# Wait placement and step order in the software pipelines of a four-layer adjacency kernel

A Trainium2 kernel in raw Bass, reviewed for correctness before it was run.

## The reference

~~~python
import numpy as np
import jax
import jax.numpy as jnp
def _softmax(x, axis=-1):
    return jax.nn.softmax(x, axis=axis)
def _gelu(x):
    return jax.nn.gelu(x, approximate=True)
def _silu(x):
    return jax.nn.silu(x)
def _sigmoid(x):
    return jax.nn.sigmoid(x)
def _layernorm(x, axis=-1, eps=1e-05):
    m = jnp.mean(x, axis=axis, keepdims=True)
    v = jnp.var(x, axis=axis, keepdims=True)
    return (x - m) / jnp.sqrt(v + eps)
def _scatter_add(tgt, idx, src, axis=0):
    return tgt.at[idx].add(src)
def _segment_sum(src, seg, n):
    return jax.ops.segment_sum(src, seg, n)
kernel_name = 'mk_adj_preln_d4_adj_r2_645b92'
def setup_inputs(seed: int=0):
    np.random.seed(seed)
    _w = jnp.asarray
    def _rec_inputs():
        import jax
        import jax.numpy as jnp
        _gk = jax.random.key(seed)
        x = 7.22e-05 + 1 * jax.random.normal(jax.random.fold_in(_gk, 1), (64, 128, 128), jnp.float32)
        _a = jax.random.bernoulli(jax.random.fold_in(_gk, 2), 0.03125, (64, 128, 128))
        _a = jnp.logical_or(_a, jnp.eye(128, dtype=bool))
        _af = _a.astype(jnp.float32)
        _af = _af * jax.random.uniform(jax.random.fold_in(_gk, 3), (64, 128, 128), jnp.float32, 0.05, 1)
        adj = _af
        return (x, adj)
    x, adj = _rec_inputs()
    def _L0_gnn_setup():
        import jax, jax.numpy as jnp
        import numpy as np
        T, N, D = (8, 2048, 128)
        NUM_LAYERS = 1
        key = jax.random.key(seed)
        ks = jax.random.split(key, 8)
        s = 1.0 / np.sqrt(D)
        return {'x_seq': jax.random.normal(ks[0], (T, N, D), jnp.float32), 'A_seq': jax.random.uniform(ks[1], (T, N, N), jnp.float32), 'pool_p': jax.random.normal(ks[2], (D,), jnp.float32) * s, 'W_ih': jax.random.normal(ks[3], (3 * D, D), jnp.float32) * s, 'W_hh': jax.random.normal(ks[4], (3 * D, D), jnp.float32) * s, 'b_ih': jnp.zeros((3 * D,), jnp.float32), 'b_hh': jnp.zeros((3 * D,), jnp.float32), 'W0': jax.random.normal(ks[5], (NUM_LAYERS, D, D), jnp.float32) * s}
    _L0_gnn_all = _L0_gnn_setup()
    _L0_gnn_in = {k: v for k, v in _L0_gnn_all.items() if k in ('pool_p', 'W_ih', 'W_hh', 'b_ih', 'b_hh', 'W0')}
    del _L0_gnn_all
    def _L1_gnn_setup():
        import jax, jax.numpy as jnp
        import numpy as np
        B, N, D = (8, 256, 128)
        key = jax.random.key(seed)
        ks = jax.random.split(key, 10)
        s = 1.0 / np.sqrt(D)
        u = lambda k, shape: jax.random.uniform(k, shape, jnp.float32, -s, s)
        return {'h_e': jax.random.normal(ks[0], (B, N, D), jnp.float32), 'adj': jax.random.uniform(ks[1], (B, N, N), jnp.float32), 'W_ioux': u(ks[2], (2 * D, D)), 'b_ioux': u(ks[3], (2 * D,)), 'W_iouh': u(ks[4], (2 * D, D)), 'b_iouh': u(ks[5], (2 * D,)), 'W_coux': u(ks[6], (D, D)), 'b_coux': u(ks[7], (D,)), 'W_couh': u(ks[8], (D, D)), 'b_couh': u(ks[9], (D,))}
    _L1_gnn_all = _L1_gnn_setup()
    _L1_gnn_in = {k: v for k, v in _L1_gnn_all.items() if k in ('W_ioux', 'b_ioux', 'W_iouh', 'b_iouh', 'W_coux', 'b_coux', 'W_couh', 'b_couh')}
    del _L1_gnn_all
    def _L2_gnn_setup():
        import jax, jax.numpy as jnp
        import numpy as np
        D_IN = 128
        D_HID = 256
        key = jax.random.key(seed)
        k1, k2, k3, k4, k5, k6 = jax.random.split(key, 6)
        x = jax.random.normal(k1, (8, 2048, D_IN), dtype=jnp.float32)
        adj = jax.random.uniform(k2, (8, 2048, 2048), dtype=jnp.float32)
        s1 = 1.0 / np.sqrt(D_IN)
        s2 = 1.0 / np.sqrt(D_HID)
        W1 = jax.random.uniform(k3, (D_IN, D_HID), dtype=jnp.float32, minval=-s1, maxval=s1)
        b1 = jax.random.uniform(k4, (D_HID,), dtype=jnp.float32, minval=-s1, maxval=s1)
        W2 = jax.random.uniform(k5, (D_HID, D_IN), dtype=jnp.float32, minval=-s2, maxval=s2)
        b2 = jax.random.uniform(k6, (D_IN,), dtype=jnp.float32, minval=-s2, maxval=s2)
        eps = jnp.zeros((1,), dtype=jnp.float32)
        return {'x': x, 'adj': adj, 'eps': eps, 'W1': W1, 'b1': b1, 'W2': W2, 'b2': b2}
    _L2_gnn_all = _L2_gnn_setup()
    _L2_gnn_in = {k: v for k, v in _L2_gnn_all.items() if k in ('eps', 'W1', 'b1', 'W2', 'b2')}
    del _L2_gnn_all
    def _L3_gnn_setup():
        import jax, jax.numpy as jnp
        import numpy as np
        B, K, H = (32, 512, 128)
        LN_EPS = 1e-05
        def layer_norm(x, gamma, beta):
            mu = jnp.mean(x, axis=-1, keepdims=True)
            var = jnp.mean(jnp.square(x - mu), axis=-1, keepdims=True)
            return (x - mu) * jax.lax.rsqrt(var + LN_EPS) * gamma + beta
        key = jax.random.key(seed)
        k1, k2, k3, k4 = jax.random.split(key, 4)
        x = jax.random.normal(k1, (B, K, H), dtype=jnp.float32)
        adj = jax.random.uniform(k2, (B, K, K), dtype=jnp.float32)
        s = 1.0 / np.sqrt(H)
        W_rel = jax.random.normal(k3, (H, H), dtype=jnp.float32) * s
        b_rel = jnp.zeros((H,), dtype=jnp.float32)
        W_root = jax.random.normal(k4, (H, H), dtype=jnp.float32) * s
        ln_gamma = jnp.ones((H,), dtype=jnp.float32)
        ln_beta = jnp.zeros((H,), dtype=jnp.float32)
        return {'x': x, 'adj': adj, 'W_rel': W_rel, 'b_rel': b_rel, 'W_root': W_root, 'ln_gamma': ln_gamma, 'ln_beta': ln_beta}
    _L3_gnn_all = _L3_gnn_setup()
    _L3_gnn_in = {k: v for k, v in _L3_gnn_all.items() if k in ('W_rel', 'b_rel', 'W_root', 'ln_gamma', 'ln_beta')}
    del _L3_gnn_all
    return {'x': x, 'adj': adj, 'L0_gnn_pool_p': _L0_gnn_in['pool_p'], 'L0_gnn_W_ih': _L0_gnn_in['W_ih'], 'L0_gnn_W_hh': _L0_gnn_in['W_hh'], 'L0_gnn_b_ih': _L0_gnn_in['b_ih'], 'L0_gnn_b_hh': _L0_gnn_in['b_hh'], 'L0_gnn_W0': _L0_gnn_in['W0'], 'L1_gnn_W_ioux': _L1_gnn_in['W_ioux'], 'L1_gnn_b_ioux': _L1_gnn_in['b_ioux'], 'L1_gnn_W_iouh': _L1_gnn_in['W_iouh'], 'L1_gnn_b_iouh': _L1_gnn_in['b_iouh'], 'L1_gnn_W_coux': _L1_gnn_in['W_coux'], 'L1_gnn_b_coux': _L1_gnn_in['b_coux'], 'L1_gnn_W_couh': _L1_gnn_in['W_couh'], 'L1_gnn_b_couh': _L1_gnn_in['b_couh'], 'L2_gnn_eps': _L2_gnn_in['eps'], 'L2_gnn_W1': _L2_gnn_in['W1'], 'L2_gnn_b1': _L2_gnn_in['b1'], 'L2_gnn_W2': _L2_gnn_in['W2'], 'L2_gnn_b2': _L2_gnn_in['b2'], 'L3_gnn_W_rel': _L3_gnn_in['W_rel'], 'L3_gnn_b_rel': _L3_gnn_in['b_rel'], 'L3_gnn_W_root': _L3_gnn_in['W_root'], 'L3_gnn_ln_gamma': _L3_gnn_in['ln_gamma'], 'L3_gnn_ln_beta': _L3_gnn_in['ln_beta']}
def reference(x, adj, L0_gnn_pool_p, L0_gnn_W_ih, L0_gnn_W_hh, L0_gnn_b_ih, L0_gnn_b_hh, L0_gnn_W0, L1_gnn_W_ioux, L1_gnn_b_ioux, L1_gnn_W_iouh, L1_gnn_b_iouh, L1_gnn_W_coux, L1_gnn_b_coux, L1_gnn_W_couh, L1_gnn_b_couh, L2_gnn_eps, L2_gnn_W1, L2_gnn_b1, L2_gnn_W2, L2_gnn_b2, L3_gnn_W_rel, L3_gnn_b_rel, L3_gnn_W_root, L3_gnn_ln_gamma, L3_gnn_ln_beta):
    import jax
    import jax.numpy as jnp
    def _L0_gnn_ref(x_seq, A_seq, pool_p, W_ih, W_hh, b_ih, b_hh, W0):
        import jax, jax.numpy as jnp
        import numpy as np
        T, N, D = (8, 2048, 128)
        NUM_LAYERS = 1
        k = W0.shape[-1]
        p_norm = jnp.linalg.norm(pool_p)
        def gru_cell(h, xin):
            gi = xin @ W_ih.T + b_ih
            gh = h @ W_hh.T + b_hh
            i_r, i_z, i_n = jnp.split(gi, 3, axis=-1)
            h_r, h_z, h_n = jnp.split(gh, 3, axis=-1)
            r = jax.nn.sigmoid(i_r + h_r)
            z = jax.nn.sigmoid(i_z + h_z)
            n = jnp.tanh(i_n + r * h_n)
            return (1.0 - z) * n + z * h
        def step(W, inp):
            x, A = inp
            score = x @ pool_p / p_norm
            vals, idx = jax.lax.top_k(score, k)
            x_hat = x[idx] * jnp.tanh(vals)[:, None]
            W_new = gru_cell(W[-1], x_hat)[None]
            out = A @ (x @ W_new[-1])
            return (W_new, out)
        _, outs = jax.lax.scan(step, W0, (x_seq, A_seq))
        return outs
    def _L1_gnn_ref(h_e, adj, W_ioux, b_ioux, W_iouh, b_iouh, W_coux, b_coux, W_couh, b_couh):
        import jax, jax.numpy as jnp
        import numpy as np
        B, N, D = (8, 256, 128)
        n = h_e.shape[1]
        d = jnp.sum(adj, axis=-1)
        dinv = jnp.where(d != 0, 1.0 / jnp.where(d != 0, d, 1.0), 0.0)
        norm_adjT = jnp.swapaxes(adj, 1, 2) * dinv[:, :, None]
        def step(h, i):
            x = jnp.take(h_e, i, axis=1)
            row = jnp.take(norm_adjT, i, axis=1)
            x_par = jnp.einsum('bj,bjd->bd', row, h)
            iou = x @ W_ioux.T + b_ioux + x_par @ W_iouh.T + b_iouh
            r, z = jnp.split(iou, 2, axis=1)
            r, z = (jax.nn.sigmoid(r), jax.nn.sigmoid(z))
            hc = jnp.tanh(x @ W_coux.T + b_coux + x_par * r @ W_couh.T + b_couh)
            h_new = z * x_par + (1.0 - z) * hc
            h = jax.lax.dynamic_update_slice(h, h_new[:, None, :], (0, i, 0))
            return (h, None)
        h_out, _ = jax.lax.scan(step, h_e, jnp.arange(n))
        return h_out
    def _L2_gnn_ref(x, adj, eps, W1, b1, W2, b2):
        import jax, jax.numpy as jnp
        import numpy as np
        D_IN = 128
        D_HID = 256
        aggregated = jnp.einsum('bnm,bmd->bnd', adj, x)
        h = (1.0 + eps) * x + aggregated
        h = jax.nn.relu(h @ W1 + b1)
        return h @ W2 + b2
    def _L3_gnn_ref(x, adj, W_rel, b_rel, W_root, ln_gamma, ln_beta):
        import jax, jax.numpy as jnp
        import numpy as np
        B, K, H = (32, 512, 128)
        LN_EPS = 1e-05
        def layer_norm(x, gamma, beta):
            mu = jnp.mean(x, axis=-1, keepdims=True)
            var = jnp.mean(jnp.square(x - mu), axis=-1, keepdims=True)
            return (x - mu) * jax.lax.rsqrt(var + LN_EPS) * gamma + beta
        h = layer_norm(x, ln_gamma, ln_beta)
        agg = jnp.einsum('bij,bjh->bih', adj, h)
        conv = jnp.einsum('bkh,ho->bko', agg, W_rel) + b_rel + jnp.einsum('bkh,ho->bko', h, W_root)
        return x + jax.nn.relu(conv)
    h = jnp.maximum(_layernorm(x, axis=-1), 0.0)
    x = x + _L0_gnn_ref(h, adj, L0_gnn_pool_p, L0_gnn_W_ih, L0_gnn_W_hh, L0_gnn_b_ih, L0_gnn_b_hh, L0_gnn_W0)
    h = jnp.maximum(_layernorm(x, axis=-1), 0.0)
    x = x + _L1_gnn_ref(h, adj, L1_gnn_W_ioux, L1_gnn_b_ioux, L1_gnn_W_iouh, L1_gnn_b_iouh, L1_gnn_W_coux, L1_gnn_b_coux, L1_gnn_W_couh, L1_gnn_b_couh)
    h = jnp.maximum(_layernorm(x, axis=-1), 0.0)
    x = x + _L2_gnn_ref(h, adj, L2_gnn_eps, L2_gnn_W1, L2_gnn_b1, L2_gnn_W2, L2_gnn_b2)
    h = jnp.maximum(_layernorm(x, axis=-1), 0.0)
    x = x + _L3_gnn_ref(h, adj, L3_gnn_W_rel, L3_gnn_b_rel, L3_gnn_W_root, L3_gnn_ln_gamma, L3_gnn_ln_beta)
    return x
_drawn_inputs = setup_inputs
def setup_inputs(seed=0):
    import zlib
    import numpy as np
    out = dict(_drawn_inputs(seed))
    spreads = {'L0_gnn_b_ih': (0.0, 0.1),
     'L0_gnn_b_hh': (0.0, 0.1),
     'L3_gnn_b_rel': (0.0, 2.0),
     'L3_gnn_ln_gamma': (1.0, 0.6),
     'L3_gnn_ln_beta': (0.0, 0.8)}
    factors = {'L0_gnn_W0': 8.0,
     'L1_gnn_W_ioux': 8.0,
     'L1_gnn_b_ioux': 64.0,
     'L1_gnn_b_iouh': 64.0,
     'L1_gnn_W_coux': 3.992,
     'L1_gnn_b_coux': 64.0,
     'L1_gnn_W_couh': 7.927,
     'L1_gnn_b_couh': 47.941,
     'L2_gnn_W1': 2.736,
     'L2_gnn_b1': 62.8,
     'L2_gnn_b2': 33.754}
    for name, (base, spread) in spreads.items():
        noise = np.random.default_rng([zlib.crc32(name.encode()), seed]).standard_normal(out[name].shape)
        drawn = base * np.exp(spread * noise) if base else spread * noise
        out[name] = jnp.asarray(drawn.astype(out[name].dtype))
    for name, factor in factors.items():
        out[name] = (out[name] * factor).astype(out[name].dtype)
    return out
~~~

## The kernel before

This version deadlocked:

~~~text
DeadlockException: Deadlock detected!
simulate(): machine quiescent with 21 timeline(s) still parked — deadlock:
  core 0 I-1046: parked on SemWait { wait: SyncWait { sync_type: semaphore, id: 161, ant_name: Some("adj_part1"), wait_mode: sem_ge_imm, wait_value: Some(7), wait_reg: None }, receive_overhead_ns: 35 }
  core 0 I-1048: parked on DeviceAcquire { device: Engine { engine: Pool, component: WAIT_STAGE }, role: OTHER, parts: DeviceParts { mask: 65535, mode: 0 } }
  core 0 I-1050: parked on DeviceAcquire { device: Engine { engine: Pool, component: WAIT_STAGE }, role: OTHER, parts: DeviceParts { mask: 65535, mode: 0 } }
  core 0 I-1052: parked on DeviceAcquire { device: Engine { engine: Pool, component: WAIT_STAGE }, role: OTHER, parts: DeviceParts { mask: 65535, mode: 0 } }
  core 0 I-1054: parked on DeviceAcquire { device: Engine { engine: Pool, component: WAIT_STAGE }, role: OTHER, parts: DeviceParts { mask: 65535, mode: 0 } }
  core 0 I-1056: parked on DeviceAcquire { device: Engine { engine: Pool, component: WAIT_STAGE }, role: OTHER, parts: DeviceParts { mask: 65535, mode: 0 } }
  core 0 I-1058: parked on DeviceAcquire { device: Engine { engine: Pool, component: WAIT_STAGE }, role: OTHER, parts: DeviceParts { mask: 65535, mode: 0 } }
  core 0 I-1060: parked on DeviceAcquire { device: Engine { engine: Pool, component: WAIT_STAGE }, role: OTHER, parts: DeviceParts { mask: 65535, mode: 0 } }
[cut]
~~~

Parts that the change does not touch are left out, as marked.

~~~python
from contextlib import ExitStack
import concourse.bass as bass
from concourse import mybir
F32 = mybir.dt.float32
BF16 = mybir.dt.bfloat16
ALU = mybir.AluOpType
ACT = mybir.ActivationFunctionType
AX_X = mybir.AxisListType.X
P = 128
UN = 4
BLK = 8
GB = P // BLK
PRO = 20
LN_EPS = 1e-5
def need(eng, sem, count):
    if isinstance(count, int) and count <= 0:
        return
    eng.wait_ge(sem, count)
def pipeline(eng, total, steps):
    last = max(lag for lag, _ in steps)
    def one(s, su, q):
        for lag, step in steps:
# ... lines 23 to 37 left out
def at(tile, t):
    if isinstance(t, int):
        return tile[:, t, :]
    return tile[:, bass.ds(t, 1), :].rearrange("p a d -> p (a d)")
def rows(tensor, t):
    if isinstance(t, int):
        return tensor[t, :, :]
    return tensor[bass.ds(t, 1), :, :].rearrange("a n m -> n (a m)")
def part(tile, t, c):
    if isinstance(t, int):
        return tile[:, t, c, :]
    return tile[:, bass.ds(t, 1), c, :].rearrange("p a d -> p (a d)")
def graph_layers(nc, d, out):
    x, adj = d["x"], d["adj"]
    T, N, D = x.shape
    NBLK = N // BLK
    NG = T // GB
    assert N == P and D == P and T * BLK == 512
    at_scr = nc.dram_tensor("at_scr", (T, N, N), F32, kind="Internal").ap()
    an_scr = nc.dram_tensor("an_scr", (T, N, N), F32, kind="Internal").ap()
    x1_scr = nc.dram_tensor("x1_scr", (T, N, D), F32, kind="Internal").ap()
    h_scr = nc.dram_tensor("h_scr", (T, N, D), F32, kind="Internal").ap()
    with ExitStack() as ctx:
        def sb(name, shape):
            return ctx.enter_context(nc.sbuf_tensor(name, shape, F32))
        def sem(name):
            return ctx.enter_context(nc.semaphore(name))
        banks = [ctx.enter_context(nc.psum_tensor(f"bank{i}", [P, 512], F32)) for i in range(8)]
# ... lines 66 to 153 left out
        a1_done, ra_done, a2_done, split_done = (sem("adj_part1"), sem("adj_rest"), sem("adj_part2"),
                                                 sem("adj_part3"))
        h1_done, rh_done, h2_done = sem("h_part1"), sem("h_rest"), sem("h_part2")
        stB, mvB, rsB0, rsB = sem("stats_b"), sem("mean_var_b"), sem("var_eps_b"), sem("rstd_b")
        nmB, hB, hnat = sem("mean_rstd_b"), sem("h_b_ready"), sem("h_part3")
        ht_ps, ht_sb = sem("h_b_turned"), sem("h_t_ready")
        bR, bZ, bN, bAT, bSB, bXA, bW, bO = banks
        W_IH, W_HH, W_0, W_IX, W_IH1, W_CX, W_CH = 0, 3, 6, 7, 9, 11, 12
        def alone(eng):
            eng.sem_inc(s_alone, 1)
        xp_s = sb("xp_s", [P, BLK, T])
# ... lines 165 to 217 left out
        ac_ld = [sem(f"ac_ld{i}") for i in range(UN)]
        o_st = [sem(f"o_st{i}") for i in range(UN)]
        q_x2, q_ae = sem("x2_ready"), sem("adj_eps_ready")
        q_st = [sem(f"q_st{i}") for i in range(3)]
        q_mv = [sem(f"q_mv{i}") for i in range(3)]
        q_ve = [sem(f"q_ve{i}") for i in range(3)]
        q_rs = [sem(f"q_rs{i}") for i in range(3)]
        q_nm = [sem(f"q_nm{i}") for i in range(3)]
        q_h2 = sem("h2_ready")
        q_x2b = sem("x2b_ready")
        q_agp, q_ags = sem("agg_product"), sem("agg_copied")
        q_hip, q_his = sem("hidden_product"), sem("hidden_ready")
        q_w2p, q_x3 = sem("w2_product"), sem("x3_ready")
        q_h3, q_x3h, q_n3 = sem("h3_ready"), sem("x3h_ready"), sem("n3_ready")
        q_n3p, q_g3 = sem("n3_turned"), sem("g3_ready")
        q_y1p, q_y1, q_cvp = sem("y1_product"), sem("y1_copied"), sem("conv_product")
        q_cb, q_o = sem("conv_biased"), sem("out_ready")
        NW = 26
        block = ctx.enter_context(nc.Block())
        @block.sync
        def _(sp):
            sp.dma_start(x_res[:, 0:PRO, :], x[0:PRO, :, :].rearrange("t n d -> n t d")).then_inc(s_xload[0], 16)
            loads = [0]
            def w(dst, src):
                sp.dma_start(dst, src).then_inc(s_wload, 16)
                loads[0] += 1
            for i, name in ((W_IH, "L0_gnn_W_ih"), (W_HH, "L0_gnn_W_hh"), (W_IX, "L1_gnn_W_ioux"),
                            (W_IH1, "L1_gnn_W_iouh"), (W_CX, "L1_gnn_W_coux"), (W_CH, "L1_gnn_W_couh")):
                c = d[name].shape[0] // P
                w(w_nat[:, i:i + c, :], d[name].rearrange("(c p) k -> p c k", p=P))
            w(w_nat[:, W_0, :], d["L0_gnn_W0"].rearrange("a p k -> (a p) k"))
            w(w1[:, :, :], d["L2_gnn_W1"].rearrange("p (c k) -> p c k", c=2))
            w(w2[:, :, :], d["L2_gnn_W2"].rearrange("(c p) k -> p c k", p=P))
            w(wrr[:, 0, :], d["L3_gnn_W_rel"])
            w(wrr[:, 1, :], d["L3_gnn_W_root"])
            w(p_bc[:, :], d["L0_gnn_pool_p"].partition_broadcast(P))
            w(b2_bc[:, :], d["L2_gnn_b2"].partition_broadcast(P))
            w(brel_bc[:, :], d["L3_gnn_b_rel"].partition_broadcast(P))
            w(eps1[:, :], d["L2_gnn_eps"].partition_broadcast(P))
            c0 = 0
            for name in ("L0_gnn_b_ih", "L0_gnn_b_hh", "L1_gnn_b_ioux", "L1_gnn_b_iouh", "L1_gnn_b_coux",
                         "L1_gnn_b_couh", "L2_gnn_b1", "L3_gnn_ln_gamma", "L3_gnn_ln_beta"):
                c = d[name].shape[0] // P
                w(b_nat[c0:c0 + c, :], d[name].rearrange("(c p) -> c p", p=P))
                c0 += c
            assert loads[0] == NW - 2, loads
            sp.dma_start(x_res[:, PRO:T, :], x[PRO:T, :, :].rearrange("t n d -> n t d")).then_inc(s_xload[1], 16)
            def load_adj(t, q, u):
                need(sp, at_ps, t - UN + 1)
                need(sp, sum_done, t - UN + 1)
                need(sp, adjn_done, t - UN + 1)
                src = rows(adj, t)
                sp.dma_start(adj_s[:, u, :], src).then_inc(adj_in[u], 16)
            def store_at(t, q, u):
                need(sp, at_sb, t + 1)
                dst = rows(at_scr, t)
                sp.dma_start(dst, pa_s[:, u, 1, :]).then_inc(at_out[u], 16)
            def store_adjn(t, q, u):
                need(sp, adjn_done, t + 1)
                dst = rows(an_scr, t)
                sp.dma_start(dst, an_s[:, u, :]).then_inc(s_anout[u], 16)
            def store_x1(t, q, u):
                need(sp, x1_done, t + 1)
                sp.dma_start(rows(x1_scr, t), at(x_res, t)).then_inc(x1_out[u], 16)
            pipeline(sp, T, [(0, load_adj), (3, store_at), (5, store_adjn), (10, store_x1)])
            for u in range(UN):
                sp.wait_ge(s_anout[u], 16 * (T // UN))
            piece = bass.AP(an_scr.tensor, 0, [[N * N, T], [BLK * N + BLK, NBLK], [N, BLK], [1, BLK]])
            for m in range(NBLK):
                sp.dma_start(coef[:, m, :, :], piece[:, m, :, :]).then_inc(s_coef, 16)
            for g in range(NG):
                for k in range(BLK):
                    src = bass.AP(an_scr.tensor, g * GB * N * N + k * N + BLK,
                                  [[N * N, GB], [BLK * N + BLK, NBLK - 1], [1, BLK]])
                    sp.dma_start(next_r[k * GB:(k + 1) * GB, :, g, :], src).then_inc(s_coef, 16)
            for m in range(NBLK):
                sp.wait_ge(s_hts, m + 1)
                for g in range(NG):
                    dst = bass.AP(h_scr.tensor, g * GB * N * D + m * BLK * D, [[D, BLK], [N * D, GB], [1, D]])
                    sp.dma_start(dst, hnt_s[:, g, :]).then_inc(s_hscr, 16)
                if m < NBLK - 1:
                    sp.wait_ge(s_h3, m + 1)
                    for g in range(NG):
                        sp.dma_start(hb[m * BLK:(m + 1) * BLK, g * GB:(g + 1) * GB, :, :],
                                     hntb[:, g, :, :]).then_inc(s_hrow, 16)
            def load_ae(t, q, u):
                need(sp, q_ae, t - UN + 1)
                src = rows(at_scr, t)
                sp.dma_start(ae_in[:, u, :], src).then_inc(in_ld[u], 16)
            def load_x(t, q, u):
                need(sp, q_x2, t - UN + 1)
                sp.dma_start(h_in[:, u, :], rows(h_scr, t)).then_inc(in_ld[u], 16)
                sp.dma_start(at(x_res, t), rows(x1_scr, t)).then_inc(in_ld[u], 16)
            def load_ac(t, q, u):
                need(sp, q_cvp, t - UN + 1)
                src = rows(at_scr, t)
                sp.dma_start(ac_in[:, u, :], src).then_inc(ac_ld[u], 16)
            def store_out(t, q, u):
                need(sp, q_o, t + 1)
                dst = rows(out, t)
                sp.dma_start(dst, o_s[:, u, :]).then_inc(o_st[u], 16)
            for u in range(UN):
                sp.wait_ge(at_out[u], 16 * (T // UN))
                sp.wait_ge(x1_out[u], 16 * (T // UN))
            sp.wait_ge(s_hscr, 16 * NG * NBLK)
            sp.wait_ge(s_hrow, 16 * NG * (NBLK - 1))
            sp.wait_ge(s_xp, NBLK)
            pipeline(sp, T, [(0, load_x), (0, load_ae), (11, load_ac), (16, store_out)])
            for u in range(UN):
                sp.wait_ge(o_st[u], 16 * (T // UN))
        @block.gpsimd
        def _(pool):
            g = nc.gpsimd
            g.memset(mhalf[:, :], -0.5).then_inc(s_const, 1)
            g.memset(epsc[:, :], LN_EPS).then_inc(s_const, 1)
            g.memset(ident[:, :], 0.0).then_inc(s_const, 1)
            g.memset(below[:, :], 1.0).then_inc(s_const, 1)
            g.memset(diag16[:, :], 0.0).then_inc(s_const, 1)
            pool.wait_ge(s_const, 5)
            g.affine_select(out=ident[:, :], in_=ident[:, :], compare_op=ALU.not_equal, fill=1.0, base=0,
                            pattern=[[-1, P]], channel_multiplier=1).then_inc(s_const, 1)
            g.affine_select(out=below[:, :], in_=below[:, :], compare_op=ALU.is_gt, fill=0.0, base=0,
                            pattern=[[-1, P]], channel_multiplier=1).then_inc(s_const, 1)
            g.iota(iota[:, :], pattern=[[1, P]], base=0, channel_multiplier=0,
                   allow_small_or_imprecise_dtypes=True).then_inc(s_const, 1)
# ... lines 343 to 360 left out
            def rest(done, whole, left, parts, i, out_sem):
                def step(t, q, u):
                    need(pool, done, t + 1)
                    if not isinstance(t, int):
                        alone(pool)
                    dst = left[:, u, :] if i == 0 else part(parts, t, 2)
                    g.tensor_tensor(dst, whole[:, u, :], part(parts, t, i), ALU.subtract).then_inc(out_sem, 1)
                return step
            pipeline(pool, T, [(6, rest(a1_done, an_s, ra_s, adjb, 0, ra_done)),
                               (8, rest(a2_done, ra_s, None, adjb, 1, split_done)),
                               (1, rstd(mv_a, rsA0, mvA, rsA, rs_a)), (9, rstd(mv_b, rsB0, mvB, rsB, rs_b)),
                               (12, rest(h1_done, h_b, rh_s, hb, 0, rh_done)),
                               (13, rest(h2_done, rh_s, None, hb, 1, hnat))])
            pool.wait_ge(s_coef, 16 * (NBLK + NG * BLK))
            g.tensor_copy(cf_s[:, :, :], coef[:, 0, :, :]).then_inc(s_cfs, 1)
            def block_work(m):
                need(pool, s_xp, m + 1)
                if isinstance(m, int):
                    row = next_r[:, m, :, :]
                else:
                    row = next_r[:, bass.ds(m, 1), :, :].rearrange("p a g i -> p (a g) i")
                    alone(pool)
                for gg in range(NG):
                    last = g.tensor_tensor(bd_s[:, gg, :, :], row[:, gg:gg + 1, :].to_broadcast([P, GB, BLK]),
# ... lines 385 to 387 left out
                need(pool, s_cf, (m + 1) * (BLK - 1))
                if isinstance(m, int):
                    src = coef[:, m + 1, :, :]
                else:
                    src = coef[:, bass.ds(m + 1, 1), :, :].rearrange("p a j i -> p (a j) i")
                    alone(pool)
                g.tensor_copy(cf_s[:, :, :], src).then_inc(s_cfs, 1)
            def split_states(m):
# ... lines 396 to 408 left out
            def x2b(t, q, u):
                need(pool, q_x2, t + 1)
                if not isinstance(t, int):
                    alone(pool)
                g.tensor_tensor(at(x_res, t), x2_s[:, u, :], b2_bc[:, :], ALU.add).then_inc(q_x2b, 1)
            def x3h(t, q, u):
                need(pool, q_h3, t + 1)
                if not isinstance(t, int):
                    alone(pool)
                g.tensor_tensor(at(x_res, t), x3_s[:, u, :], h3_s[:, u, :], ALU.add).then_inc(q_x3h, 1)
            def r3(i):
# ... lines 420 to 422 left out
        def _(act):
# ... lines 424 to 449 left out
                need(act, xa_ps, t - UN + 1)
                need(act, at_ps, t + 1)
                a.activation(pa_s[:, u, 1, :], bAT[:, 0:P], ACT.Copy).then_inc(at_sb, 1)
            def row_sum(t, q, u):
                need(act, dv, (t - UN + 1) * 3)
                need(act, sum_done, t)
                need(act, adj_in[u], 16 * (q + 1))
                a.activation(junk_a[:, :], adj_s[:, u, :], ACT.Copy, accum_out=dsum[:, u, 0:1]).then_inc(sum_done, 1)
            def relu_a(t, q, u):
                need(act, xa_ps, t - UN + 1)
                need(act, nmA, q * 2 + u // 2 + 1)
                a.activation(h_a[:, u, :], at(x_res, t), ACT.Relu, bias=rs_a[:, u, 2:3],
                             scale=rs_a[:, u, 1:2]).then_inc(hA, 1)
            def tanh_score(t, q, u):
                need(act, pick_done, t - UN + 1)
                need(act, sc_done, t + 1)
                a.activation(th[:, u, :], score[:, u, :], ACT.Tanh, scale=rpn[:, 0:1]).then_inc(th_done, 1)
            def copy_xa(t, q, u):
                need(act, out_ps, t - UN + 1)
                need(act, xa_ps, t + 1)
                a.activation(xa_s[:, u, :], bXA[:, 0:2 * P], ACT.Copy).then_inc(xa_sb, 1)
            def copy_wn(t, q, u):
                need(act, out_ps, t - 1)
                need(act, wt_ps, t + 1)
                a.activation(wn_s[:, u % 2, :], bW[:, 0:P], ACT.Copy).then_inc(wn_sb, 1)
            def relu_b(t, q, u):
                need(act, rh_done, t - UN + 1)
                need(act, ht_ps, t - UN + 1)
                need(act, nmB, q * 2 + u // 2 + 1)
                a.activation(h_b[:, u, :], at(x_res, t), ACT.Relu, bias=rs_b[:, u, 2:3],
                             scale=rs_b[:, u, 1:2]).then_inc(hB, 1)
            def split_h1(t, q, u):
                need(act, x1_out[u], 16 * (q + 1))
                need(act, hB, t + 1)
                if not isinstance(t, int):
                    alone(act)
                a.activation(part(hb, t, 0), h_b[:, u, :], ACT.Copy).then_inc(h1_done, 1)
            def split_a1(t, q, u):
                need(act, adjn_done, t + 1)
                if not isinstance(t, int):
                    alone(act)
                a.activation(part(adjb, t, 0), an_s[:, u, :], ACT.Copy).then_inc(a1_done, 1)
            def split_a2(t, q, u):
                need(act, ra_done, t + 1)
                if not isinstance(t, int):
                    alone(act)
                a.activation(part(adjb, t, 1), ra_s[:, u, :], ACT.Copy).then_inc(a2_done, 1)
            def split_h2(t, q, u):
                need(act, rh_done, t + 1)
                if not isinstance(t, int):
                    alone(act)
                a.activation(part(hb, t, 1), rh_s[:, u, :], ACT.Copy).then_inc(h2_done, 1)
            def copy_ht(t, q, u):
                need(act, wt_ps, min(t + 4, T) if isinstance(t, int) else t + 4)
                need(act, ht_ps, t + 1)
                if isinstance(t, int):
                    dst = h_t[:, :, t:t + 1]
                else:
                    alone(act)
                    dst = h_t[:, :, bass.ds(t, 1)]
                a.activation(dst, bW[:, P:2 * P].rearrange("p (n a) -> p n a", a=1), ACT.Copy).then_inc(ht_sb, 1)
            pipeline(act, T, [(7, sig_r), (4, tanh_score), (7, sig_z), (2, row_sum), (7, tanh_n), (2, copy_at),
                              (5, copy_xa), (8, copy_wn), (3, relu_a), (11, relu_b), (5, split_a1), (7, split_a2),
                              (12, split_h1), (11, copy_ht), (13, split_h2)])
            adjb_rows = adjb.rearrange("p t c n -> p (t c) n")
            def next_adj(m, piece):
                first = slice(piece * GB * 3, (piece + 1) * GB * 3)
                if isinstance(m, int):
                    src = adjb_rows[:, first, m * BLK:(m + 1) * BLK]
                else:
                    src = adjb_rows[:, first, bass.ds(m * BLK, BLK)]
                a.activation(ab_s[:, piece * GB:(piece + 1) * GB, :, :].rearrange("p t c i -> p (t c) i"), src,
                             ACT.Copy).then_inc(s_ab, 1)
            act.wait_ge(split_done, T)
            for piece in range(NG):
                next_adj(0, piece)
            def nodes(m, is_last):
                for k in range(BLK):
                    n = m * BLK + k
                    col = slice(k * T, (k + 1) * T)
                    need(act, s_r2p, n + 1)
                    need(act, s_rx, n)
                    a.activation(rg[:, :], bR[:, col], ACT.Sigmoid, bias=bias[:, 2:3]).then_inc(s_r2, 1)
                    need(act, s_z2p, n + 1)
                    need(act, s_hcu, n)
                    a.activation(zg[:, :], bZ[:, col], ACT.Sigmoid, bias=bias[:, 3:4]).then_inc(s_z2, 1)
                    need(act, s_c2p, n + 1)
                    a.activation(hc[:, :], bN[:, col], ACT.Tanh, bias=bias[:, 4:5]).then_inc(s_hc, 1)
                    if k < NG and not is_last:
                        next_adj(m + 1, k)
                    if k == 0 and not (isinstance(m, int) and m == 0):
                        need(act, s_hr, m)
                        a.activation(hntb[:, :, 1, :], hrest[:, :, :], ACT.Copy).then_inc(s_h2, 1)
                need(act, s_hscr, 16 * NG * m)
                need(act, s_htp, m + 1)
                a.activation(hnt_s[:, :, :], bW[:, :], ACT.Copy).then_inc(s_hts, 1)
                if not is_last:
                    need(act, s_hrow, 16 * NG * m)
                    need(act, s_hts, m + 1)
                    a.activation(hntb[:, :, 0, :], hnt_s[:, :, :], ACT.Copy).then_inc(s_h1, 1)
            nodes(0, False)
            with act.Fori(1, NBLK - 1) as m:
                nodes(m, False)
            nodes(NBLK - 1, True)
            def relu2(t, q, u):
                need(act, q_agp, t - UN + 1)
                need(act, q_nm[0], q * 2 + u // 2 + 1)
                a.activation(h2_s[:, u, :], x2_s[:, u, :], ACT.Relu, bias=rs3[:, 0, u, 2:3],
                             scale=rs3[:, 0, u, 1:2]).then_inc(q_h2, 1)
            def copy_agg(t, q, u):
                need(act, q_hip, (t - UN + 1) // 2 if isinstance(t, int) else 2 * q + (u // 2) - 1)
                need(act, q_agp, t + 1)
                a.activation(agg_s[:, u, :], (banks[0], banks[7])[u % 2][:, 0:P], ACT.Copy).then_inc(q_ags, 1)
            def hidden(t, q, u):
                if u % 2 == 0:
                    return
                need(act, q_w2p, t - UN + 1)
                need(act, q_hip, q * 2 + u // 2 + 1)
                for c in range(2):
                    a.activation(hid_s[:, u // 2, c, :], banks[1][:, 2 * c * P:2 * (c + 1) * P], ACT.Relu,
                                 bias=bcol[:, 12 + c:13 + c]).then_inc(q_his, 1)
            def relu3(t, q, u):
                need(act, q_x3h, t - UN + 1)
                need(act, q_n3, t - UN + 1)
                need(act, q_nm[1], q * 2 + u // 2 + 1)
                a.activation(h3_s[:, u, :], x3_s[:, u, :], ACT.Relu, bias=rs3[:, 1, u, 2:3],
                             scale=rs3[:, 1, u, 1:2]).then_inc(q_h3, 1)
            def norm_h3(t, q, u):
                need(act, q_n3p, t - UN + 1)
# ... lines 579 to 593 left out
        def _(dve):
# ... lines 595 to 610 left out
            def aggregate(st, mv, st_sem, mv_sem):
                def step(t, q, u):
                    need(dve, st_sem, t + 1)
                    if not isinstance(t, int):
                        alone(dve)
                    v.bn_aggr(mv[:, u, :], st[:, u, :]).then_inc(mv_sem, 1)
                return step
# ... lines 618 to 632 left out
            def stats_a(t, q, u):
                if isinstance(t, int):
                    dve.wait_ge(s_xload[0 if t < PRO else 1], 16)
                elif not xload[0]:
                    dve.wait_ge(s_xload[1], 16)
                spread_of(lambda t, u: at(x_res, t), st_a, stA)(t, q, u)
# ... lines 639 to 697 left out
            def stats_b(t, q, u):
                need(dve, x1_done, t + 1)
                if not isinstance(t, int):
                    alone(dve)
                spread_of(lambda t, u: at(x_res, t), st_b, stB)(t, q, u)
            pipeline(dve, T, [(7, gate_n), (3, sum2), (7, gate_n2), (4, rank1), (7, one_minus_z), (3, sum3),
# ... lines 704 to 710 left out
            def nodes(m, is_last):
                VS = 80
# ... lines 713 to 723 left out
                for k in range(BLK):
                    n = m * BLK + k
                    h_in = h_t[:, n, :] if isinstance(m, int) else \
                        h_t[:, bass.ds(n, 1), :].rearrange("p a b -> p (a b)")
                    need(dve, s_xpr, n + 1)
                    need(dve, s_r2, n + 1)
                    v.tensor_tensor(rx[:, :], rg[:, :], xp_s[:, k, :], ALU.mult).then_inc(s_rx, 1)
                    need(dve, s_z2, n + 1)
                    c_zx = count(v.tensor_tensor(zx[:, k % 2, :], zg[:, :], xp_s[:, k, :], ALU.mult))
                    v.tensor_scalar(omz2[:, k % 2, :], zg[:, :], -1.0, 1.0, ALU.mult, ALU.add).then_inc(s_hcu, 1)
                    after(c_zx)
                    c_zxh = count(v.tensor_tensor(zxh[:, k % 2, :], zx[:, k % 2, :], h_in, ALU.subtract))
                    need(dve, s_hcu, n + 1)
                    need(dve, s_hc, n + 1)
                    c_t1 = count(v.tensor_tensor(t1[:, k % 2, :], omz2[:, k % 2, :], hc[:, :], ALU.mult))
                    if k == 0:
                        need(dve, s_dtp, m)
                        need(dve, s_htp, m)
                    after(max(c_t1, c_zxh))
                    c_dl = count(v.tensor_tensor(dl_s[:, :, k, :], grouped(t1[:, k % 2, :]), grouped(zxh[:, k % 2, :]), ALU.add))
                    if k == BLK - 1:
                        after(c_dl)
                        dve.sem_inc(s_dl, 1)
                    if k < BLK - 1:
                        rest = BLK - 1 - k
                        bank = (bSB, bXA)[k % 2]
                        need(dve, s_cf, m * (BLK - 1) + k + 1)
                        after(c_dl)
                        c_p1 = count(v.tensor_tensor(grouped(p1[:, k % 2, :]), grouped(bank[:, 0:T]), dl_s[:, :, k, :],
                                                     ALU.mult))
                        if k == 0:
                            after(evac)
                        after(c_p1)
                        v.tensor_tensor(xp_s[:, k + 1, :], xp_s[:, k + 1, :], p1[:, k % 2, :], ALU.add).then_inc(s_xpr, 1)
                        if rest > 1:
                            wide = dl_s[:, :, k, :].rearrange("p g (a b) -> p a g b", a=1)\
                                .to_broadcast([P, rest - 1, NG, GB])
                            c_p2 = count(v.tensor_tensor(
                                p2[:, 0:rest - 1, :].rearrange("p i (g b) -> p i g b", g=NG),
                                bank[:, T:rest * T].rearrange("p (i g b) -> p i g b", b=GB, g=NG), wide, ALU.mult))
                            after(c_p2)
                            c_x = count(v.tensor_tensor(xp_s[:, k + 2:BLK, :], xp_s[:, k + 2:BLK, :],
                                                        p2[:, 0:rest - 1, :], ALU.add))
                            after(c_x)
                    h = v.tensor_tensor(hn2[:, :, k, :], grouped(t1[:, k % 2, :]), grouped(zx[:, k % 2, :]), ALU.add)
                    if k < BLK - 1:
                        count(h)
                        h2 = None
                    else:
                        h.then_inc(s_hn, 1)
                    if k < BLK - 1:
                        dve.sem_inc(s_cfu, 1)
                if not is_last:
                    need(dve, s_dtp, m + 1)
                    v.tensor_copy(dt_s[:, :, :], bO[:, :]).then_inc(s_dts, 1)
                while done[0] < VS:
                    dve.sem_inc(s_v, VS - done[0])
                    done[0] = VS
            nodes(0, False)
            with dve.Fori(1, NBLK - 1) as m:
                nodes(m, False)
            nodes(NBLK - 1, True)
            dve.wait_ge(s_xp, NBLK)
            def x2(t, q, u):
                need(dve, q_x2b, t - UN + 1)
                need(dve, in_ld[u], 48 * (q + 1))
                v.tensor_tensor(x2_s[:, u, :], at(x_res, t), h_in[:, u, :], ALU.add).then_inc(q_x2, 1)
            def x3(t, q, u):
                need(dve, q_x3h, t - UN + 1)
                need(dve, q_x2b, t + 1)
                need(dve, q_w2p, t + 1)
                v.tensor_tensor(x3_s[:, u, :], at(x_res, t), (banks[2], banks[6])[u % 2][:, 0:P],
                                ALU.add).then_inc(q_x3, 1)
            def spread3(i, src, ready):
                def step(t, q, u):
                    need(dve, ready, t + 1)
                    v.bn_stats(st3[:, i, u, :], src[:, u, :]).then_inc(q_st[i], 1)
                return step
            def aggregate3(i):
                return aggregate(st3[:, i, :, :], mv3[:, i, :, :], q_st[i], q_mv[i])
            def finish_a(t, q, u):
                need(dve, q_cvp, t + 1)
                v.tensor_tensor(cb_s[:, u, :], banks[4 + u % 2][:, P:2 * P], brel_bc[:, :], ALU.add).then_inc(q_cb, 1)
            def finish_b(t, q, u):
                need(dve, o_st[u], 16 * q)
                need(dve, q_x3h, t + 1)
                need(dve, q_cb, t + 1)
                v.scalar_tensor_tensor(out=o_s[:, u, :], in0=cb_s[:, u, :], scalar=0.0, in1=at(x_res, t),
                                       op0=ALU.max, op1=ALU.add).then_inc(q_o, 1)
            def nm3(i, h_sem):
                return mean_rstd(mv3[:, i, :, :], rs3[:, i, :, :], q_rs[i], h_sem, q_nm[i])
            pipeline(dve, T, [(7, x3), (1, x2), (2, nm3(0, q_h2)), (8, nm3(1, q_h3)), (11, nm3(2, q_n3)), (15, finish_a),
                              (7, spread3(1, x3_s, q_x3)), (1, spread3(0, x2_s, q_x2)), (10, spread3(2, h3_s, q_h3)),
                              (7, aggregate3(1)), (1, aggregate3(0)), (10, aggregate3(2)), (15, finish_b)])
        @block.tensor
        def _(pe):
            mm, turn = nc.tensor.matmul, nc.tensor.transpose
            pe.wait_ge(s_wload, 16 * (NW - 2))
            pe.wait_ge(s_const, 8)
            for i in range(13):
                ins = turn(banks[i // 4][:, (i % 4) * P:(i % 4 + 1) * P], w_nat[:, i, :], ident[:, :])
                if i % 4 == 3:
                    ins.then_inc(s_wt_ps, 1)
            turn(banks[3][:, P:P + 16], b_nat[:, :], ident[0:16, 0:16]).then_inc(s_wt_ps, 1)
            pe.wait_ge(s_wt_sb, 5)
            def add(out_, l, r, start=False):
                return mm(out_, l, r, start=start, stop=True, skip_group_check=True)
            def turn_adj(t, q, u):
                need(pe, at_sb, t)
                need(pe, adj_in[u], 16 * (q + 1))
                turn(bAT[:, 0:P], adj_s[:, u, :], ident[:, :]).then_inc(at_ps, 1)
            def spread(t, q, u):
                need(pe, adjn_done, t)
                need(pe, sc_done, t + 1)
                need(pe, dv, t * 3 + 3)
                turn(bSB[:, 0:P], score[:, u, :].to_broadcast([P, P]), ident[:, :])
                turn(bSB[:, P:2 * P], dsum[:, u, 3:4].to_broadcast([P, P]), ident[:, :]).then_inc(sb_ps, 1)
            def pick_rows(t, q, u):
                need(pe, xa_sb, t)
                need(pe, hA, t + 1)
                need(pe, at_sb, t + 1)
                need(pe, pick_done, t + 1)
                mm(bXA[:, 0:2 * P], h_a[:, u, :], pa_s[:, u, :, :].rearrange("p c n -> p (c n)"),
                   start=True, stop=True).then_inc(xa_ps, 1)
            def gru_in(t, q, u):
                if u % 2 == 0:
                    return
                two = xa_s[:, u - 1:u + 1, 0:P]
                need(pe, xa_sb, t + 1)
                for bank, done, w in ((bR, r_done, W_IH), (bZ, z_done, W_IH + 1), (bN, pre_done, W_IH + 2)):
                    need(pe, done, t - 1)
                    add(bank[:, 0:2 * P].rearrange("p (c n) -> p c n", c=2), w_t[:, w, :], two, True)
# ... lines 856 to 870 left out
            def turn_h(t, q, u):
                need(pe, ht_sb, t)
                need(pe, wn_sb, min(t + 3, T) if isinstance(t, int) else t + 3)
                need(pe, hB, t + 1)
                turn(bW[:, P:2 * P], h_b[:, u, :], ident[:, :]).then_inc(ht_ps, 1)
            pipeline(pe, T, [(7, gru_state), (9, layer0), (5, pick_rows), (4, spread), (2, turn_adj), (11, turn_h),
                             (8, turn_w), (5, gru_in)])
            TERMS = ((0, 0), (0, 1), (1, 0), (0, 2), (1, 1), (2, 0))
# ... lines 879 to 885 left out
            def own_part(bank, done, w, m):
                need(pe, done, m * BLK)
                if isinstance(m, int):
                    src = h_t[:, m * BLK:(m + 1) * BLK, :]
                else:
                    alone(pe)
                    src = h_t[:, bass.ds(m * BLK, BLK), :]
                add(bank[:, :], w_t[:, w, :], src.rearrange("p n b -> p (n b)"), True)
            def spread_row(m, k):
                c = m * (BLK - 1) + k
                need(pe, s_cfu, c - 1)
                if k == 0:
                    need(pe, s_cfs, m + 1)
                    if not isinstance(m, int):
                        alone(pe)
                elif not isinstance(m, int):
                    alone(pe)
                bank = (bSB, bXA)[k % 2]
                for i in range(k + 1, BLK):
# ... lines 905 to 917 left out
            def nodes(m, is_last):
                share = [0, 0, 10, 11, 11, 11, 11, 10]
                b0 = 0
                for k in range(BLK):
                    n = m * BLK + k
                    col = slice(k * T, (k + 1) * T)
                    todo = list(range(b0, b0 + share[k])) if not is_last else []
                    b0 += share[k]
                    need(pe, s_xpr, n + 1)
# ... lines 927 to 936 left out
                    if k < BLK - 2:
                        spread_row(m, k + 1)
                    elif k == BLK - 1 and not is_last:
                        own_part(bR, s_r2, W_IX, m + 1)
                    if todo:
                        gather(m + 1, todo[half:])
                assert b0 == T, b0
                def turn_states():
# ... lines 945 to 948 left out
                    ins.then_inc(s_htp, 1)
                if not is_last:
                    need(pe, s_dts, m)
                    need(pe, s_dl, m + 1)
# ... lines 953 to 972 left out
            def aggregate(t, q, u):
                need(pe, q_ags, t - 1)
                need(pe, q_h2, t + 1)
                need(pe, q_ae, t + 1)
                mm((banks[0], banks[7])[u % 2][:, 0:P], h2_s[:, u, :], ae_s[:, u, :], start=True,
# ... lines 978 to 1007 left out
_INS = ['x', 'adj', 'L0_gnn_pool_p', 'L0_gnn_W_ih', 'L0_gnn_W_hh', 'L0_gnn_b_ih', 'L0_gnn_b_hh', 'L0_gnn_W0',
# ... lines 1009 to 1011 left out
def kernel(**inputs):
# ... lines 1013 to 1018 left out
    for name in _INS:
        a = _np.ascontiguousarray(inputs[name])
        arrays[f"in_{name}_dram"] = a
        dram[name] = nc.dram_tensor(f"in_{name}_dram", a.shape, _mybir.dt.from_np(a.dtype), kind="ExternalInput").ap()
    out = nc.dram_tensor("out_0_dram", inputs["x"].shape, _mybir.dt.float32, kind="ExternalOutput").ap()
# ... lines 1024 to 1027 left out
~~~

## The change

The kernel runs four graph layers as hand-synchronised software pipelines, with a prologue, a dynamic loop and an epilogue on each engine. This revision reorders the ScalarE steps of the first pipeline so that the second-layer activation is issued before the new-weight copy, which matches the order in which TensorE turns the two through one PSUM bank. It also makes the x1 store wait until the previous store on the same semaphore slot has been consumed. In the last pipeline, the x2 and x3 adds now wait until the activation that read the slot's previous contents has finished.

~~~diff
--- before.py
+++ after.py
@@ -276,8 +276,11 @@
                 need(sp, adjn_done, t + 1)
                 dst = rows(an_scr, t)
                 sp.dma_start(dst, an_s[:, u, :]).then_inc(s_anout[u], 16)
             def store_x1(t, q, u):
+                need(sp, h1_done, t - UN + 1)
+                if not isinstance(t, int):
+                    alone(sp)
                 need(sp, x1_done, t + 1)
                 sp.dma_start(rows(x1_scr, t), at(x_res, t)).then_inc(x1_out[u], 16)
             pipeline(sp, T, [(0, load_adj), (3, store_at), (5, store_adjn), (10, store_x1)])
             for u in range(UN):
@@ -508,9 +511,9 @@
                     alone(act)
                     dst = h_t[:, :, bass.ds(t, 1)]
                 a.activation(dst, bW[:, P:2 * P].rearrange("p (n a) -> p n a", a=1), ACT.Copy).then_inc(ht_sb, 1)
             pipeline(act, T, [(7, sig_r), (4, tanh_score), (7, sig_z), (2, row_sum), (7, tanh_n), (2, copy_at),
-                              (5, copy_xa), (8, copy_wn), (3, relu_a), (11, relu_b), (5, split_a1), (7, split_a2),
+                              (5, copy_xa), (3, relu_a), (11, relu_b), (8, copy_wn), (5, split_a1), (7, split_a2),
                               (12, split_h1), (11, copy_ht), (13, split_h2)])
             adjb_rows = adjb.rearrange("p t c n -> p (t c) n")
             def next_adj(m, piece):
                 first = slice(piece * GB * 3, (piece + 1) * GB * 3)
@@ -785,12 +788,14 @@
             nodes(NBLK - 1, True)
             dve.wait_ge(s_xp, NBLK)
             def x2(t, q, u):
                 need(dve, q_x2b, t - UN + 1)
+                need(dve, q_h2, t - UN + 1)
                 need(dve, in_ld[u], 48 * (q + 1))
                 v.tensor_tensor(x2_s[:, u, :], at(x_res, t), h_in[:, u, :], ALU.add).then_inc(q_x2, 1)
             def x3(t, q, u):
                 need(dve, q_x3h, t - UN + 1)
+                need(dve, q_h3, t - UN + 1)
                 need(dve, q_x2b, t + 1)
                 need(dve, q_w2p, t + 1)
                 v.tensor_tensor(x3_s[:, u, :], at(x_res, t), (banks[2], banks[6])[u % 2][:, 0:P],
                                 ALU.add).then_inc(q_x3, 1)
~~~

## The check

The check is the build for the chip, then a run in the instruction-level simulator with its race detector on. The run must end, and the outputs must be finite and agree with the reference within bounds. The ways it can end:

A. it passes
B. a data race: two accesses to the same memory (SBUF, PSUM or DRAM) that nothing orders, a PSUM bank conflict among them
C. a semaphore race: a wait that different increments can meet, or an increment or clear that is not ordered with a wait and can change what the wait sees
D. deadlock or hang: instructions wait on each other for ever, whether the build finds the cycle, the simulator stops, or the run times out
E. NaN or inf turns up in an output or on the way
F. wrong values: finite, but they differ from the reference by more than the check allows
G. a read of memory that was never written or still holds another tile's data, or an access out of bounds
H. the build refuses the kernel: no space, an operand or instruction that the hardware rules do not allow, or a check of the builder such as low-precision accumulation
I. the chip stops the program with an error

## The review, before the run

**The old deadlock.** Pool is parked on `adj_part1` >= 7, which is `rest(a1_done…)` at t=6. ScalarE therefore never reached `split_a1` t=6, which belongs to its trip 11.

In that trip the old order put `copy_wn` t=3 before `relu_b` t=0. `copy_wn` needs `wt_ps` >= 4. TensorE's trip 11 issues `turn_h` t=0 before `turn_w` t=3, and `turn_h` needs `hB` >= 1 from `relu_b` t=0. That closes a cycle.

In the new order `relu_b` comes first, so `turn_h`, `turn_w`, `copy_wn` and `copy_ht` follow in turn. In general, at trip s `turn_h(s-11)` needs `relu_b(s-11)` from the same trip and `copy_wn(s-9)` from trip s-1. Both are now earlier.

**What the moved steps wait for.** `relu_b(t)` with t even needs the pair (t, t+1) from `nmB`.
- `layer0(t+1)` runs in PE trip t+10 and needs `copy_wn(t+1)` from ScalarE trip t+9.
- Pool had passed trip 10, so `rstd` for pair 0 had completed in the failed run.
- The remaining link is the DVE mean/rstd step, whose lag is not shown. Lag 10 works, unless a DVE step ahead of it in the same trip waits for `turn_w(s-8)`.

**Bank bW.** PE writes columns 0:P and P:2P while ScalarE reads both ranges. The Trainium skill's PSUM page says that two engines in one bank and quadrant collide even on different columns.
- `turn_h(t)` waits for `ht_sb` >= t and `wn_sb` >= t+3, so every earlier read is finished.
- `copy_wn(t+3)` and `copy_ht(t)` both wait for `wt_ps` >= t+4.
- The epilogue is clamped with `min(t + 3, T)` and `min(t + 4, T)`. Safe.

**x1_out.** Formerly `store_x1(t+4)` could be in flight together with `store_x1(t)` on one semaphore, so partial increments could mix. The Trainium skill's DMA page describes this hazard. Now `need(sp, h1_done, t - UN + 1)` places the next store after `split_h1(t)`, which has already waited for 16*(q+1).

No new cycle results. SP trip s waits for `split_h1(s-14)` in ScalarE trip s-2, which needs the store from SP trip s-4. The last store, t=63, needs 60 of 64 increments. No shown line waits on `s_alone`, so SP's added increments should be harmless.

**Negative register counts.** `PRO = 20` equals the greatest lag, 16, plus UN, which suggests that dynamic t starts at 4 or later. `t - UN + 1` would then stay positive inside the loop. The body of `pipeline` is not shown.

**x2_s and x3_s.**
- x2_s is read by `relu2`, `x2b` and DVE statistics. The waits on `q_h2` and `q_x2b` cover the other engines.
- x3_s is read by `relu3`, `x3h` and DVE statistics. The waits on `q_h3` and `q_x3h` cover them.
- `x2(t)` sits in DVE trip t+1 and waits for `relu2(t-4)`, whose pair statistic is ready by DVE trip t-1.
- `x3(t)` sits in trip t+7, and the statistic for `relu3(t-4)` is ready by trip t+5. Neither wait depends on a later DVE trip.

**Other reuse.**
- h_b is guarded by `rh_done` and `ht_ps`.
- rh_s and ra_s are ordered through ScalarE program order behind `h1_done` and `a1_done`.
- `in_ld` is waited at its full 48, and later increments follow `q_x2`.
- The integer form in `copy_agg` is one pair short for even t. It relies on PE order behind `q_agp`; a usual product lag makes that enough.

**Numerics and shapes.** No formula, shape or dtype changes. `finish_b` still yields relu(conv) plus x3+h3.

**Least trust.** The DVE list of the first pipeline is not shown, so the place of the `nmB` step against state-buffer waits is unproven. Everything after trip 11 also did not run in the previous version, including the dynamic loops and the last pipeline. A missed ordering there is the likeliest alternative.

Chances: A 54%, B 15%, C 5%, D 12%, E 2%, F 6%, G 3%, H 2%, I 1%.

Forecast: A.

## The result

The version passed the check.

## Why

**The order swap on ScalarE.** The earlier version's stop fixes the place. Pool's `rest(a1_done, …)` has lag 6 and waits for `adj_part1` >= 7, so t=6. Its producer `split_a1` has lag 5, so t=6 falls in ScalarE trip 11.

In trip 11 the old ScalarE list reads `copy_wn` (lag 8, t=3), `relu_a`, `relu_b` (lag 11, t=0), `split_a1` (t=6). TensorE's trip 11 reads `turn_h` (lag 11, t=0), then `turn_w` (lag 8, t=3). `copy_wn(3)` waits for `wt_ps` >= 4, taken to be `turn_w(3)`, whose body is left out. `turn_w(3)` stands behind `turn_h(0)`, which has `need(pe, hB, t + 1)`. That increment comes from `relu_b(0)`, which stood behind `copy_wn(3)`. So the cycle closed, and `split_a1(6)` was never reached.

With `(11, relu_b), (8, copy_wn)`, `relu_b(0)` needs nothing from that trip's `turn_w`. The chain then runs `relu_b(0)`, `turn_h(0)`, `turn_w(3)`, `copy_wn(3)`. The same pattern recurs at every later trip that holds both turns.

A slip of one would bring the cycle back: had `turn_h` waited for `wn_sb` >= t+4, `turn_h(0)` would need `copy_wn(3)`, which needs `turn_w(3)` behind it (not run).

**Bank bW.** `relu_b` does not touch it, so the move leaves its protocol intact. `turn_h(t)` waits for `ht_sb` >= t and `wn_sb` >= t+3, so earlier reads are over. `copy_wn(t+3)` and `copy_ht(t)` both wait for `wt_ps` >= t+4, behind both TensorE writes.

**x1_out.** Each slot's semaphore serves every fourth store. With only `need(sp, x1_done, t + 1)`, stores t-4 and t could be in flight on one semaphore. Now `need(sp, h1_done, t - UN + 1)` needs `split_h1(t-4)`, which has waited for `x1_out[u]` at `16 * (q + 1)` for its own t. Writing `t - UN` would admit the store after `split_h1(t-5)`, which is another slot (not run). No cycle follows: SP trip s has t=s-10 and needs `split_h1(s-14)`, in ScalarE trip s-2, which needs the store of SP trip s-4.

**x2_s.** `x2(t)` overwrites what `relu2(t-4)` reads. `q_x2b` does not by itself cover that reader, because the body of `x2b` waits only for `q_x2`. The new `need(dve, q_h2, t - UN + 1)` does. It closes no cycle through the pair statistic: `x2(t)` is in trip t+1, and with `nm3(0, …)` at lag 2 the pair holding t-4 is done by trip t-1. A wait for `relu2(t-1)` at odd t would need the pair statistic that `x2(t)` itself feeds (not run).

**x3_s.** Here the added wait is already implied: `q_x3h` >= t-3 means `x3h(t-4)` is done, and `x3h` begins with `need(pool, q_h3, t + 1)`. It is harmless.

**agg_s.** At whole-number t the wait in `copy_agg` is one pair short for even t: t=4 gives 0, the dynamic form gives 1. The pass with the race detector fits the ordering through `q_agp` and TensorE order, whose lags are left out.

**Not settled.** No run leaves out a single edit, so the runs prove neither the `x1_out` nor the `x2_s` wait necessary. The stop shown is explained by the swap alone.

## On a chip

No run on a chip is shown. The Trainium skill's page "DMA: Bandwidth & Descriptors" describes the up to 16 engines of one DMA finishing independently, so the per-slot waits on full counts carry the safety there. By the code these orders do not depend on timing, but the parts left out cannot be judged in that respect.

## The review in hindsight

The forecast was right. The deciding step was to turn `adj_part1` >= 7 into t=6, then into ScalarE trip 11, and to lay that trip's list beside TensorE's. This put `copy_wn` t=3 ahead of `relu_b` t=0 on one engine and `turn_h` t=0 ahead of `turn_w` t=3 on the other, so the swap could be seen to break the cycle. The review then checked each added wait for a new cycle by comparing trips.

It named the DVE mean/rstd step as the unproven link, which was fair, since most of that list is left out. The pass closes it.

One small lack: for x3_s the review wrote "The waits on `q_h3` and `q_x3h` cover them" and treated the case like x2_s. The line `need(pool, q_h3, t + 1)` in `x3h` shows that `q_x3h` alone already implied the `relu3` read was over. For x2_s the body of `x2b` shows no such chain, so in the lines printed the wait on `q_h2` is what orders the add behind its ScalarE reader.

## What to carry to other kernels

When steps with different lags share one engine's list, write out one trip for both engines and compare the order of each producer and consumer pair. Two lists that visit their producer and consumer pairs in opposite orders can stop the whole machine, even though every single wait looks satisfiable.
Before adding a wait on a reused slot, list every reader of the slot and ask whether an existing wait already implies that reader is done. For DMAs that share a semaphore and are waited for one by one rather than at the total, make the next one wait until the previous full count has been seen.
